# A change to a kernel

A Trainium2 kernel in raw Bass. Each change is traced through the code before it is run; then its result is given, and at the end why.

## The inputs

From the reference program:

~~~python
kernel_name = 'mk_seq_preln_d1_jaxref_r8_724a04'
_drawn_inputs = setup_inputs
def setup_inputs(seed: int=0):
    np.random.seed(seed)
    _w = jnp.asarray
    def _L0_attn_setup():
        import jax, jax.numpy as jnp
        import numpy as np
        B, S, D, H = (4, 1024, 128, 16)
        HD = D // H
        def elu_feature_map(x):
            return jax.nn.elu(x) + 1.0
        key = jax.random.key(seed)
        k1, k2, k3 = jax.random.split(key, 3)
        x = jax.random.normal(k1, (B, S, D), dtype=jnp.float32)
        w_qkv = jax.random.normal(k2, (3 * D, D), dtype=jnp.float32) * D ** (-0.5)
        w_out = jax.random.normal(k3, (D, D), dtype=jnp.float32) * D ** (-0.5)
        return {'x': x, 'w_qkv': w_qkv, 'w_out': w_out}
    _L0_attn_in = _L0_attn_setup()
    def _L0_ffn_setup():
        import jax, jax.numpy as jnp
        import numpy as np
        import math
        B, S, H, I, E = (4, 256, 128, 512, 8)
        TOP_K = 2
        CAPACITY_FACTOR = 1.25
        key = jax.random.key(seed)
        k1, k2, k3, k4, k5 = jax.random.split(key, 5)
        x = jax.random.normal(k1, (B, S, H), dtype=jnp.float32)
        W_router = jax.random.normal(k2, (E, H), dtype=jnp.float32) * (1.0 / math.sqrt(H))
        b_router = jnp.zeros((E,), dtype=jnp.float32)
        experts_inter = jax.random.normal(k3, (E, H, I), dtype=jnp.float32) * 0.02
        experts_out = jax.random.normal(k4, (E, I, H), dtype=jnp.float32) * 0.02
        return {'x': x, 'W_router': W_router, 'b_router': b_router, 'experts_inter': experts_inter, 'experts_out': experts_out}
    _L0_ffn_in = _L0_ffn_setup()
    _d = {'L0_attn_x': _L0_attn_in['x'], 'L0_attn_w_qkv': _L0_attn_in['w_qkv'], 'L0_attn_w_out': _L0_attn_in['w_out'], 'L0_ffn_W_router': _L0_ffn_in['W_router'], 'L0_ffn_b_router': _L0_ffn_in['b_router'], 'L0_ffn_experts_inter': _L0_ffn_in['experts_inter'], 'L0_ffn_experts_out': _L0_ffn_in['experts_out']}
    _x0 = _d['L0_attn_x']
    _d['L0_attn_x'] = jax.random.normal(jax.random.fold_in(jax.random.key(seed), 1), (8, 1024, 128), dtype=_x0.dtype)
    del _x0
    return _d
def setup_inputs(seed=0):
    import zlib
    import numpy as np
    out = dict(_drawn_inputs(seed))
    spreads = {'L0_ffn_b_router': (0.0, 0.8)}
    factors = {'L0_ffn_experts_inter': 2.682}
    for name, (base, spread) in spreads.items():
        noise = np.random.default_rng([zlib.crc32(name.encode()), seed]).standard_normal(out[name].shape)
        drawn = base * np.exp(spread * noise) if base else spread * noise
        out[name] = jnp.asarray(drawn.astype(out[name].dtype))
    for name, factor in factors.items():
        out[name] = (out[name] * factor).astype(out[name].dtype)
    return out
~~~

## The kernel

This version passes the check below. Parts that the changes do not touch are left out, as marked.

~~~python
from contextlib import ExitStack
import concourse.bass as bass
from concourse import mybir
F32 = mybir.dt.float32
BF16 = mybir.dt.bfloat16
I32 = mybir.dt.int32
U32 = mybir.dt.uint32
ALU = mybir.AluOpType
ACT = mybir.ActivationFunctionType
AX = mybir.AxisListType
P = 128
HEADS = 16
TOP = 2
LN_EPS = 1e-5
NORM_MIN = 1e-6
ON_QUEUE = 16
FAR = 16384.0
class Seq:
    def __init__(self, n, parity, half):
        self.n, self.u, self.half = n, parity, half
    @staticmethod
    def fixed(n):
        return Seq(n, n % 2, n // 2)
    def shift(self, k):
        if isinstance(self.n, int):
            return Seq.fixed(self.n + k)
        v = self.u + k
        return Seq(self.n + k, v % 2, self.half + v // 2)
def wait(eng, sem, value, most=None):
    if isinstance(value, int):
        if most is not None:
            value = min(value, most)
        if value <= 0:
            return
    eng.wait_ge(sem, value)
class Chain:
    def __init__(self, eng, sem, per):
        self.eng, self.sem, self.per = eng, sem, per
    def begin(self, b):
        self.base, self.j = b.n * self.per, 0
    def link(self, ins):
        self.j += 1
        assert self.j <= self.per
        ins.then_inc(self.sem, 1)
        self.eng.wait_ge(self.sem, self.base + self.j)
    def end(self):
        assert self.j == self.per, (self.j, self.per)
def moe_layer(nc, x, w_qkv, w_out, w_router, b_router, w_inter, w_exp_out, out):
    NB, S, D = x.shape
    E, _, I = w_inter.shape
    TILES = S // P
    CH = 2
    TC = TILES // CH
    HD = D // HEADS
    CAP = -(-NB * S * 5 // (E * 4))
    ET = CAP // P
    PAIR = 2
    NCH = ET // PAIR
    IB = I // P
    PAY = D + E + 1
    ON = D + HEADS
# ... lines 62 to 65 left out
    places = nc.dram_tensor("places", [E * CAP, PAY], F32).ap()
    places_v = places.rearrange("(e p t) c -> e p (t c)", e=E, p=P)
    w2_v = w_exp_out.rearrange("e (c p) h -> e p c h", p=P)
    with ExitStack() as ctx:
        def sb(name, shape, dt=F32):
            return ctx.enter_context(nc.sbuf_tensor(name, shape, dt))
        def sem(name):
            return ctx.enter_context(nc.semaphore(name))
        bank = [ctx.enter_context(nc.psum_tensor(f"bank{i}", [P, 512], F32)) for i in range(8)]
        ident = sb("ident", [P, P])
        ident_bf = sb("ident_bf", [P, P], BF16)
        before = sb("before", [P, P], BF16)
# ... lines 78 to 124 left out
        place_k = sb("place_k", [P, TOP, TILES, E])
        mask_bf = sb("mask_bf", [P, TILES, E], BF16)
        seen = sb("seen", [P, E], F32)
        seen_bf = sb("seen_bf", [P, E], BF16)
        choice = sb("choice", [P, TOP, TILES])
        spot = sb("spot", [P, 2, TOP, TILES], I32)
        rows = sb("rows", [P, 2, ET, PAY])
        w1 = sb("w1", [P, 2, I])
        w2 = sb("w2", [P, 2, IB, D])
        rt_t = sb("rt_t", [P, 2, PAIR * P])
        hid = sb("hid", [P, 2, IB, PAIR * P])
        yo = sb("yo", [P, 2, ET, D])
        w_in, wr_in = sem("w_in"), sem("wr_in")
        x_in = [sem(f"x_in{u}") for u in range(2)]
        const_z, const_done, payload_ids = sem("const_z"), sem("const_done"), sem("payload_ids")
        empty_set, empty_stored = sem("empty_set"), sem("empty_stored")
        ones_set = sem("ones_set")
        wr_summed, wr_sum_kept = sem("wr_summed"), sem("wr_sum_kept")
        w_turned, w_kept = sem("w_turned"), sem("w_kept")
        n_chain, var1, ln1_log, root1, ln1_ready, xn_ready = (
# ... lines 145 to 161 left out
        logits_made, logits_kept, c_chain, shifted, exps, mask_ready = (
            sem(s) for s in ("logits_made", "logits_kept", "c_chain", "shifted", "exps", "mask_ready"))
        d_chain, places_read, offset_chain = sem("d_chain"), sem("places_read"), sem("offset_chain")
        pool_going = sem("pool_going")
        pos_made, spots_ready = sem("pos_made"), sem("spots_ready")
        sent = [sem(f"sent{u}") for u in range(2)]
        rows_in = [sem(f"rows_in{u}") for u in range(2)]
        w1_in = [sem(f"w1_in{u}") for u in range(2)]
        w2_in = [sem(f"w2_in{u}") for u in range(2)]
        r_turned, rt_ready, h_made, h_act, h_dve, e_made, yo_ready = (
            sem(s) for s in ("r_turned", "rt_ready", "h_made", "h_act", "h_dve", "e_made", "yo_ready"))
        added = [sem(f"added{u}") for u in range(2)]
        b_t0, b_t1, b_k, b_q, b_g, b_o0, b_o1, b_y = bank
        o_bank = [b_o0, b_o1]
        b_t = [b_t0, b_t1]
        GT0, KV0 = 160, 320
        POS0 = TILES * E
        LOOP = (3, 7)
        def run(eng, step):
            for t in range(-1, LOOP[0]):
                step(Seq.fixed(t) if t >= 0 else None, t)
            with eng.Fori(0, (LOOP[1] - LOOP[0]) // 2) as i:
                for k in range(2):
                    step(Seq(i * 2 + (LOOP[0] + k), (LOOP[0] + k) % 2, i + (LOOP[0] + k) // 2), LOOP[0] + k)
            for t in range(LOOP[1], NB + 2):
                step(Seq.fixed(t), t)
        def stages(b, t):
            def at(k):
                if not 0 <= t - k < NB:
                    return None
                return Seq.fixed(t - k) if b is None else b.shift(-k)
            return at(-1), at(0), at(1), at(2)
        def run_pairs(eng, pair):
            pair([Seq.fixed(0), Seq.fixed(1)])
            with eng.Fori(1, E // 2) as i:
                pair([Seq(i * 2, 0, i), Seq(i * 2 + 1, 1, i)])
        def run_experts(eng, expert):
            run_pairs(eng, lambda pair: [expert(e) for e in pair])
        block = ctx.enter_context(nc.Block())
        @block.sync
        def _(sp):
            def load_x(b):
                wait(sp, x_in[b.u], b.half * ON_QUEUE)
                sp.dma_start(xs[:, b.n].rearrange("p t d -> p (t d)"), x_v[b.n]).then_inc(x_in[b.u], ON_QUEUE)
            load_x(Seq.fixed(0))
            sp.dma_start(w_raw[:, 0:3, :], w_qkv.rearrange("(c p) d -> p c d", p=P)).then_inc(w_in, ON_QUEUE)
            sp.dma_start(w_raw[:, 3, :], w_out).then_inc(w_in, ON_QUEUE)
            sp.dma_start(wr_raw[:], w_router).then_inc(w_in, ON_QUEUE)
            sp.dma_start(bias_e[:], b_router.rearrange("(a e) -> a e", a=1).to_broadcast([P, E])).then_inc(wr_in, ON_QUEUE)
            load_x(Seq.fixed(1))
            sp.wait_ge(empty_set, 2)
            for e in range(E):
                sp.dma_start(places_v[e], empty[:].rearrange("p t c -> p (t c)")).then_inc(empty_stored, ON_QUEUE)
            with sp.Fori(1, NB // 2) as i:
                for u in range(2):
                    load_x(Seq(i * 2 + u, u, i))
            def load_expert(e):
                wait(sp, e_made, (e.half - 1) * 2 * NCH + (e.u + 1) * NCH)
                wait(sp, added[e.u], e.half * ET * ON_QUEUE)
                sp.dma_start(rows[:, e.u].rearrange("p t c -> p (t c)"), places_v[e.n]).then_inc(rows_in[e.u], ON_QUEUE)
                sp.dma_start(w1[:, e.u], w_inter[e.n]).then_inc(w1_in[e.u], ON_QUEUE)
                sp.dma_start(w2[:, e.u], w2_v[e.n]).then_inc(w2_in[e.u], ON_QUEUE)
            with sp.Fori(0, NB // 2) as i:
                for u in range(2):
                    sp.wait_ge(x1_ready, (i * 2 + u) * CH + CH)
                    sp.dma_start(out_v[i * 2 + u], x1[:, u].rearrange("p t d -> p (t d)")).then_inc(x1_stored[u], ON_QUEUE)
            for u in range(2):
                sp.wait_ge(sent[u], NB // 2 * TILES * TOP * ON_QUEUE)
            for u in range(2):
                load_expert(Seq.fixed(u))
            with sp.Fori(1, E // 2) as i:
                for u in range(2):
                    load_expert(Seq(i * 2 + u, u, i))
        @block.gpsimd
        def _(pool):
            g = nc.gpsimd
            g.memset(ident[:], 0.0).then_inc(const_z, 1)
            g.memset(before[:], 1.0).then_inc(const_z, 1)
            g.memset(head_mask[:], 1.0).then_inc(const_z, 1)
            g.memset(head_sel[:], 1.0).then_inc(const_z, 1)
            g.memset(ones_bf[:], 1.0).then_inc(const_done, 1)
            g.memset(ones_f[:], 1.0).then_inc(const_done, 1)
            pool.wait_ge(const_z, 4)
            g.affine_select(out=ident[:], in_=ident[:], compare_op=ALU.not_equal, fill=1.0, base=0,
                            pattern=[[-1, P]], channel_multiplier=1).then_inc(const_done, 1)
# ... lines 247 to 250 left out
            g.affine_select(out=head_sel[:], in_=head_sel[:], compare_op=ALU.is_ge, fill=0.0, base=0,
                            pattern=[[-HD, HEADS]], channel_multiplier=1).then_inc(const_z, 1)
            pool.wait_ge(const_z, 6)
            g.affine_select(out=head_mask[:], in_=head_mask[:], compare_op=ALU.is_ge, fill=0.0, base=HD - 1,
                            pattern=[[HD, HEADS], [0, HD]], channel_multiplier=-1).then_inc(const_done, 1)
            g.affine_select(out=head_sel[:], in_=head_sel[:], compare_op=ALU.is_ge, fill=0.0, base=HD - 1,
                            pattern=[[HD, HEADS]], channel_multiplier=-1).then_inc(const_done, 1)
            g.iota(number_e[:], pattern=[[0, TILES], [1, E]], base=0, channel_multiplier=0,
                   allow_small_or_imprecise_dtypes=True).then_inc(const_done, 1)
            g.iota(base_e[:], pattern=[[0, TILES], [CAP, E]], base=int(FAR), channel_multiplier=0,
                   allow_small_or_imprecise_dtypes=True).then_inc(const_done, 1)
            for u in range(2):
                g.iota(pay[:, u, :, D + E].bitcast(I32), pattern=[[1, TILES]], base=(u - 2) * S,
                       channel_multiplier=TILES).then_inc(payload_ids, 1)
            def send(b):
                for t in range(TILES):
                    for k in range(TOP):
                        if t == 0 and k == 0:
                            pool.wait_ge(empty_stored, E * ON_QUEUE)
                            pool.wait_ge(pay_x, b.n + 1)
                            pool.wait_ge(spots_ready, b.n + 1)
                            pool.sem_inc(pool_going, 1)
                        g.indirect_dma_start(
                            out=places, out_offset=bass.IndirectOffsetOnAxis(ap=spot[:, b.u, k, t:t + 1], axis=0),
                            in_=pay[:, b.u, t, :], in_offset=None, bounds_check=E * CAP - 1,
                            oob_is_err=False).then_inc(sent[b.u], ON_QUEUE)
            with pool.Fori(0, NB // 2) as i:
                for u in range(2):
                    send(Seq(i * 2 + u, u, i))
            def add(e):
                if e.u == 1:
                    pool.wait_ge(added[0], (e.half + 1) * (ET * ON_QUEUE))
                else:
                    pool.wait_ge(added[1], e.half * (ET * ON_QUEUE))
                for m in range(NCH):
                    for stored in x1_stored:
                        pool.wait_ge(stored, NB // 2 * ON_QUEUE)
                    pool.wait_ge(yo_ready, e.n * NCH + (m + 1))
                    pool.sem_inc(pool_going, 1)
                    for k in range(PAIR):
                        t = m * PAIR + k
                        g.indirect_dma_start(
                            out=out_rows,
                            out_offset=bass.IndirectOffsetOnAxis(ap=rows[:, e.u, t, D + E:PAY].bitcast(I32), axis=0),
                            in_=yo[:, e.u, t, :], in_offset=None, bounds_check=NB * S - 1, oob_is_err=False,
                            compute_op=ALU.add).then_inc(added[e.u], ON_QUEUE)
            run_experts(pool, add)
            for u in range(2):
                pool.wait_ge(added[u], E // 2 * ET * ON_QUEUE)
        @block.tensor
        def _(pe):
# ... lines 302 to 304 left out
            for c in range(4):
                turn(b_t0[:, c * P:(c + 1) * P], w_raw[:, c, :], ident[:])
            turn(b_t1[:, 0:E], wr_raw[:], ident[0:E, 0:E]).then_inc(w_turned, 1)
            def step(b, t):
                n_, a, bb, c_ = stages(b, t)
                def turn_x(c):
                    if c == 0:
                        pe.wait_ge(xn_ready, a.n + 1)
                    wait(pe, ot_ready[c], a.n - 1)
                    for k in range(TC):
                        ins = turn(b_t[c][:, k * P:(k + 1) * P], xn[:, a.u, c * TC + k, 0:D], ident[:])
                    ins.then_inc(x_turned[c], 1)
                def make_kv():
                    pe.wait_ge(gt_kept, bb.n + 1)
                    mm(b_g[:, KV0:KV0 + P], gt_sb[:], w_t[:, 2, :], start=True, stop=True).then_inc(kv_made, 1)
                def make_kq(c):
                    pe.wait_ge(xt_ready[c], a.n + 1)
                    wait(pe, phik_ready, a.n * CH + c)
                    for k in range(TC):
                        ins = mm(b_k[:, k * P:(k + 1) * P], xt[:, c, k * P:(k + 1) * P], w_t[:, 1, :],
                                 start=True, stop=True)
                    ins.then_inc(k_made, 1)
                    wait(pe, phiq_ready, a.n * CH + c)
                    mm(b_q[:], w_t[:, 0, :], xt[:, c, :], start=True, stop=True).then_inc(q_made, 1)
                def positions():
                    pe.wait_ge(mask_ready, c_.n + 1)
                    pos = b_y[:, POS0:2 * POS0].rearrange("p (t e) -> p t e", e=E)
                    mm(pos, ones_bf[:], seen_bf[:].rearrange("p (a e) -> p a e", a=1).to_broadcast([P, TILES, E]),
                       start=True, stop=False)
                    for j in range(TILES):
                        m = mask_bf[:, j:j + 1, :]
                        if j < TILES - 1:
                            mm(pos[:, j + 1:, :], ident_bf[:], m.to_broadcast([P, TILES - 1 - j, E]),
                               start=False, stop=False)
                        ins = mm(pos, before[:], m.to_broadcast([P, TILES, E]), start=False, stop=(j == TILES - 1))
                    ins.then_inc(pos_made, 1)
                def make_o(c):
                    if c == 0:
                        pe.wait_ge(kvn_ready, bb.n + 1)
                        pe.wait_ge(phiq_ready, bb.n * CH + CH)
                    wait(pe, o_ready, bb.n * CH + c)
                    for k in range(TC):
                        ins = mm(o_bank[k // 2][:, (k % 2) * 256:(k % 2) * 256 + ON],
                                 phiqt[:, bb.u, c, k * P:(k + 1) * P], kvn[:], start=True, stop=True)
                    ins.then_inc(o_made, 1)
                def make_g(c):
                    pe.wait_ge(phik_ready, a.n * CH + (c + 1))
                    if c == 0:
                        wait(pe, kvn_ready, a.n)
                    for k in range(TC):
                        ins = mm(b_g[:, 0:D + 1], phik[:, c, k * P:(k + 1) * P], xn[:, a.u, c * TC + k, :],
                                 start=(c == 0 and k == 0), stop=(c == 1 and k == TC - 1))
                    ins.then_inc(g_made if c else g_half, 1)
                def turn_o(c):
                    pe.wait_ge(o_ready, bb.n * CH + (c + 1))
                    wait(pe, xt_ready[c], bb.n + 2, NB)
                    wait(pe, x1t_ready[c], bb.n)
                    for k in range(TC):
                        ins = turn(b_t[c][:, k * P:(k + 1) * P], on[:, c, k * P:(k + 1) * P], ident[:])
                    ins.then_inc(o_turned[c], 1)
                def turn_x1(c):
                    pe.wait_ge(x1_ready, c_.n * CH + CH)
                    wait(pe, xt_ready[c], c_.n + 3, NB)
                    for k in range(TC):
                        ins = turn(b_t[c][:, k * P:(k + 1) * P], x1[:, c_.u, c * TC + k, :], ident[:])
                    ins.then_inc(x1_turned[c], 1)
                def make_y(c):
                    pe.wait_ge(ot_ready[c], bb.n + 1)
                    if c == 0:
                        wait(pe, places_read, bb.n)
                    else:
                        pe.wait_ge(x1_ready, bb.n * CH + 1)
                    for k in range(TC):
                        ins = mm(b_y[:, k * P:(k + 1) * P], ot[:, c, k * P:(k + 1) * P], w_t[:, 3, :],
                                 start=True, stop=True)
                    ins.then_inc(y_made, 1)
                def route(c):
                    pe.wait_ge(x1t_ready[c], c_.n + 1)
                    if c == 0:
                        pe.wait_ge(x1_ready, c_.n * CH + CH)
                        pe.wait_ge(wr_sum_kept, 1)
                    for k in range(TC):
                        j = c * TC + k
                        ins = mm(b_y[:, j * E:(j + 1) * E], x1t[:, c, k * P:(k + 1) * P], wr_t[:],
                                 start=True, stop=True)
                    if c == 1:
                        ins.then_inc(logits_made, 1)
# ... lines 392 to 418 left out
                    make_y(0)
                    make_y(1)
                if a:
                    pe.wait_ge(g_kept, a.n + 1)
                    turn(b_g[:, GT0:GT0 + P], g_sb[:, 0:D], ident[:]).then_inc(g_turned, 1)
            pe.wait_ge(w_kept, 1)
            mm(b_y[:, 0:E], ones_f[:], wr_t[:], start=True, stop=True).then_inc(wr_summed, 1)
            run(pe, step)
            pe.wait_ge(spots_ready, NB)
            def expert(e):
                def turn_rows(m):
                    if m == 0:
                        pe.wait_ge(rows_in[e.u], (e.half + 1) * ON_QUEUE)
                    wait(pe, rt_ready, e.n * NCH + (m - 1))
                    for k in range(PAIR):
                        ins = turn(bank[(e.u * NCH + m) % 2][:, k * P:(k + 1) * P],
                                   rows[:, e.u, m * PAIR + k, 0:D], ident[:])
                    ins.then_inc(r_turned, 1)
                def hidden(m):
                    if m == 0:
                        pe.wait_ge(w1_in[e.u], (e.half + 1) * ON_QUEUE)
                    pe.wait_ge(rt_ready, e.n * NCH + (m + 1))
                    v = (e.u * NCH + m) % 2
                    for i in range(IB):
                        ins = mm(bank[2 + 2 * v + i // 2][:, (i % 2) * 256:(i % 2) * 256 + PAIR * P],
                                 w1[:, e.u, i * P:(i + 1) * P], rt_t[:, v, :], start=True, stop=True)
                    ins.then_inc(h_made, 1)
                def expert_out(m):
                    if m == 0:
                        pe.wait_ge(w2_in[e.u], (e.half + 1) * ON_QUEUE)
                    pe.wait_ge(h_act, e.n * NCH + (m + 1))
                    pe.wait_ge(h_dve, e.n * NCH + (m + 1))
                    wait(pe, yo_ready, e.n * NCH + (m - 1))
                    v = (e.u * NCH + m) % 2
                    for k in range(PAIR):
                        for i in range(IB):
                            ins = mm(bank[6 + v][:, k * P:(k + 1) * P], hid[:, v, i, k * P:(k + 1) * P],
                                     w2[:, e.u, i, :], start=(i == 0), stop=(i == IB - 1))
                    ins.then_inc(e_made, 1)
                return turn_rows, hidden, expert_out
            def pair(experts):
                chunks = [(expert(e), m) for e in experts for m in range(NCH)]
                for j, ((turn_rows, hidden, expert_out), m) in enumerate(chunks):
                    if j == 0:
                        turn_rows(m)
                    if j + 1 < len(chunks):
                        chunks[j + 1][0][0](chunks[j + 1][1])
                    hidden(m)
                    if j:
                        chunks[j - 1][0][2](chunks[j - 1][1])
                expert_out(m)
            run_pairs(pe, pair)
        @block.scalar
        def _(act):
            f = nc.scalar.activation
            def step(b, t):
                n_, a, bb, c_ = stages(b, t)
                def keep_xt(c):
                    act.wait_ge(x_turned[c], a.n + 1)
                    wait(act, q_made, (a.n - 1) * CH + (c + 1))
                    nc.scalar.copy(xt[:, c, :], b_t[c][:]).then_inc(xt_ready[c], 1)
                def exps_kq(c):
                    for made, relu, ready, src, dst in (
                            (k_made, k_relu, phik_ready, b_k, kx), (q_made, q_relu, phiq_ready, b_q, qx)):
                        act.wait_ge(made, a.n * CH + (c + 1))
                        wait(act, ready, (a.n - 1) * CH + (c + 1))
                        f(dst[:, c, :], src[:], ACT.Relu, scale=-1.0).then_inc(relu, 1)
                    for relu, done, dst in ((k_relu, k_exp, kx), (q_relu, q_exp, qx)):
                        act.wait_ge(relu, a.n * CH + (c + 1))
                        f(dst[:, c, :], dst[:, c, :], ACT.Exp, scale=-1.0).then_inc(done, 1)
                def keep_ot(c):
                    act.wait_ge(o_turned[c], bb.n + 1)
                    wait(act, y_made, (bb.n - 1) * CH + (c + 1))
                    nc.scalar.copy(ot[:, c, :], b_t[c][:]).then_inc(ot_ready[c], 1)
                def keep_x1t(c):
                    act.wait_ge(x1_turned[c], c_.n + 1)
                    wait(act, logits_made, c_.n)
                    nc.scalar.copy(x1t[:, c, :], b_t[c][:]).then_inc(x1t_ready[c], 1)
                def rough_root(s, ln, var, log, root):
                    act.wait_ge(var, s.n + 1)
                    f(ln[:, 5, :], ln[:, 4, :], ACT.Ln).then_inc(log, 1)
                    act.wait_ge(log, s.n + 1)
                    f(ln[:, 6, :], ln[:, 5, :], ACT.Exp, scale=-0.5).then_inc(root, 1)
                def first_norm(tiles):
                    if tiles[0] == 0:
                        act.wait_ge(ln1_ready, n_.n + 1)
                        wait(act, g_made, n_.n - 1)
                    for j in tiles:
                        ins = f(xn[:, n_.u, j, 0:D], xs[:, n_.n, j, :], ACT.Identity,
                                bias=ln1[:, 9, j:j + 1], scale=ln1[:, 8, j:j + 1])
                    if tiles[-1] == TILES - 1:
                        ins.then_inc(xn_ready, 1)
                def payload(tiles):
                    if tiles[0] == 0:
                        act.wait_ge(ln2_ready, c_.n + 1)
                        wait(act, sent[c_.u], c_.half * (TILES * TOP * ON_QUEUE))
                    for j in tiles:
                        ins = f(pay[:, c_.u, j, 0:D], x1[:, c_.u, j, :], ACT.Identity,
                                bias=ln2[:, c_.u, 9, j:j + 1], scale=ln2[:, c_.u, 8, j:j + 1])
                    if tiles[-1] == TILES - 1:
                        ins.then_inc(pay_x, 1)
# ... lines 520 to 529 left out
                if c_:
                    act.wait_ge(shifted, c_.n + 1)
                    f(expo[:], expo[:], ACT.Exp).then_inc(exps, 1)
                    payload(range(TC, TILES))
# ... lines 534 to 537 left out
                if a:
                    act.wait_ge(g_made, a.n + 1)
                    wait(act, kvn_ready, a.n)
                    nc.scalar.copy(g_sb[:], b_g[:, 0:D + 1]).then_inc(g_kept, 1)
                if bb:
                    keep_ot(1)
                if n_:
                    first_norm(range(0, TILES))
                if a:
                    act.wait_ge(g_turned, a.n + 1)
                    nc.scalar.copy(gt_sb[:], b_g[:, GT0:GT0 + P]).then_inc(gt_kept, 1)
                if bb:
                    rough_root(bb, ln2[:, bb.u], var2, ln2_log, root2)
            nc.scalar.preload_act_table_set("natural_log_exp_and_others")
            run(act, step)
            def expert(e):
                for m in range(NCH):
                    v = (e.u * NCH + m) % 2
                    act.wait_ge(r_turned, e.n * NCH + (m + 1))
                    wait(act, h_made, e.n * NCH + (m - 1))
                    nc.scalar.copy(rt_t[:, v, :], bank[v][:, 0:PAIR * P]).then_inc(rt_ready, 1)
                    act.wait_ge(h_made, e.n * NCH + (m + 1))
                    wait(act, e_made, e.n * NCH + (m - 1))
                    f(hid[:, v, 0:2, :].rearrange("p i n -> p (i n)"), bank[2 + 2 * v][:], ACT.Relu).then_inc(h_act, 1)
            run_experts(act, expert)
        @block.vector
        def _(dve):
            v = nc.vector
            v.memset(empty[:], 0.0).then_inc(empty_set, 1)
            dve.wait_ge(empty_set, 1)
            v.memset(empty[:, :, D + E].bitcast(I32), NB * S).then_inc(empty_set, 1)
            v.memset(xn[:, :, :, D:D + 1], 1.0)
            v.memset(seen[:], 0.0)
            v.memset(seen_bf[:], 0.0).then_inc(ones_set, 1)
            nch, bch, och = Chain(dve, n_chain, 7), Chain(dve, b_chain, 7), Chain(dve, o_chain, 2 * CH)
            cch, dch, fch = Chain(dve, c_chain, 8), Chain(dve, d_chain, 4), Chain(dve, offset_chain, 2)
            def spread(ch, st, ln, var):
                v.tensor_tensor(ln[:, 0, :], st[:, :, 1], st[:, :, 4], ALU.add)
                v.tensor_tensor(ln[:, 1, :], st[:, :, 1], st[:, :, 4], ALU.subtract)
                ch.link(v.tensor_tensor(ln[:, 3, :], st[:, :, 2], st[:, :, 5], ALU.add))
                v.tensor_scalar(ln[:, 2, :], ln[:, 0, :], 0.5, None, ALU.mult)
                ch.link(v.tensor_tensor(ln[:, 1, :], ln[:, 1, :], ln[:, 1, :], ALU.mult))
                ch.link(v.scalar_tensor_tensor(out=ln[:, 3, :], in0=ln[:, 1, :], scalar=D / 4.0, in1=ln[:, 3, :],
                                               op0=ALU.mult, op1=ALU.add))
                v.tensor_scalar(ln[:, 4, :], ln[:, 3, :], 1.0 / D, LN_EPS, ALU.mult, ALU.add).then_inc(var, 1)
            def newton(ch, ln):
                ch.link(v.tensor_tensor(ln[:, 7, :], ln[:, 6, :], ln[:, 6, :], ALU.mult))
                ch.link(v.scalar_tensor_tensor(out=ln[:, 7, :], in0=ln[:, 7, :], scalar=-0.5, in1=ln[:, 4, :],
                                               op0=ALU.mult, op1=ALU.mult))
                ch.link(v.scalar_tensor_tensor(out=ln[:, 8, :], in0=ln[:, 7, :], scalar=1.5, in1=ln[:, 6, :],
                                               op0=ALU.add, op1=ALU.mult))
            def step(b, t):
# ... lines 590 to 606 left out
                def feature_map(c):
                    dve.wait_ge(k_exp, a.n * CH + (c + 1))
                    wait(dve, g_made if c else g_half, a.n)
                    v.scalar_tensor_tensor(out=phik[:, c, :], in0=b_k[:], scalar=0.0, in1=kx[:, c, :],
                                           op0=ALU.max, op1=ALU.add).then_inc(phik_ready, 1)
                    dve.wait_ge(q_exp, a.n * CH + (c + 1))
                    wait(dve, o_made, (a.n - 1) * CH)
                    v.scalar_tensor_tensor(out=phiqt[:, a.u, c, :], in0=b_q[:], scalar=0.0, in1=qx[:, c, :],
                                           op0=ALU.max, op1=ALU.add).then_inc(phiq_ready, 1)
                def mask_kv():
                    dve.wait_ge(kv_made, bb.n + 1)
                    wait(dve, o_made, bb.n * CH)
                    v.tensor_tensor(kvn[:, 0:D], b_g[:, KV0:KV0 + P], head_mask[:].rearrange("p h j -> p (h j)"),
                                    ALU.mult)
                    v.tensor_scalar(kvn[:, D:ON], head_sel[:], g_sb[:, D:D + 1], None, ALU.mult).then_inc(kvn_ready, 1)
                def residual(c):
                    dve.wait_ge(y_made, bb.n * CH + (c + 1))
                    if c == 0:
                        wait(dve, x1_stored[bb.u], bb.half * ON_QUEUE)
                        wait(dve, pay_x, bb.n - 1)
                    half = x1[:, bb.u, c * TC:(c + 1) * TC, :]
                    v.tensor_tensor(half, b_y[:].rearrange("p (t d) -> p t d", d=D),
                                    xs[:, bb.n, c * TC:(c + 1) * TC, :], ALU.add).then_inc(x1_ready, 1)
                    dve.wait_ge(x1_ready, bb.n * CH + (c + 1))
                    for k in range(TC):
# ... lines 632 to 635 left out
                def scale_and_shift(s, ch, ln, root, ready):
                    dve.wait_ge(root, s.n + 1)
                    newton(ch, ln)
                    ch.end()
                    v.scalar_tensor_tensor(out=ln[:, 9, :], in0=ln[:, 2, :], scalar=-1.0, in1=ln[:, 8, :],
                                           op0=ALU.mult, op1=ALU.mult).then_inc(ready, 1)
                def bcast_e(m):
                    return m[:].rearrange("p (a e) -> p a e", a=1).to_broadcast([P, TILES, E])
                def wide(m):
                    return m.rearrange("p (t a) -> p t a", a=1).to_broadcast([P, TILES, E])
                def router_offset():
                    ln = ln2[:, bb.u]
                    dve.wait_ge(ln2_ready, bb.n + 1)
                    fch.begin(bb)
                    fch.link(v.tensor_tensor(offset[:], wide(ln[:, 9, :]), bcast_e(wr_sum), ALU.mult))
                    fch.link(v.tensor_tensor(offset[:], offset[:], bcast_e(bias_e), ALU.add))
                    fch.end()
# ... lines 653 to 673 left out
                def weigh():
# ... lines 675 to 679 left out
                    v.scalar_tensor_tensor(out=mask_bf[:], in0=weight[:], scalar=0.0, in1=either[:],
                                           op0=ALU.is_gt, op1=ALU.mult).then_inc(mask_ready, 1)
                    dve.wait_ge(mask_ready, c_.n + 1)
                    wait(dve, sent[c_.u], c_.half * (TILES * TOP * ON_QUEUE))
                    v.tensor_scalar(pay[:, c_.u, :, D + E].bitcast(I32), pay[:, c_.u, :, D + E].bitcast(I32),
                                    2 * S, None, ALU.add)
# ... lines 686 to 690 left out
                def find_places():
# ... lines 692 to 695 left out
                    dch.link(v.tensor_scalar(over[:], pos, float(CAP), FAR, ALU.is_ge, ALU.mult))
                    v.tensor_tensor(place[:], pos, base_m[:], ALU.add).then_inc(places_read, 1)
                    dve.wait_ge(places_read, c_.n + 1)
                    dch.link(v.tensor_tensor(place[:], place[:], over[:], ALU.add))
# ... lines 700 to 707 left out
                if n_:
                    nch.begin(n_)
                    dve.wait_ge(x_in[n_.u], (n_.half + 1) * ON_QUEUE)
                    for k in range(TILES):
                        ins = v.bn_stats(st1[:, k, :], xs[:, n_.n, k, :])
# ... lines 713 to 740 left out
            v.tensor_copy(wr_t[:], b_t1[:, 0:E])
            dve.wait_ge(const_done, 8)
            dve.wait_ge(wr_in, ON_QUEUE)
            dve.wait_ge(payload_ids, 2)
            dve.wait_ge(ones_set, 1)
            v.tensor_copy(ident_bf[:], ident[:]).then_inc(w_kept, 1)
            dve.wait_ge(wr_summed, 1)
            v.tensor_copy(wr_sum[:], b_y[:, 0:E]).then_inc(wr_sum_kept, 1)
            run(dve, step)
            def expert(e):
                for m in range(NCH):
                    w = (e.u * NCH + m) % 2
                    dve.wait_ge(h_made, e.n * NCH + (m + 1))
                    wait(dve, e_made, e.n * NCH + (m - 1))
                    v.tensor_scalar(hid[:, w, 2:4, :].rearrange("p i n -> p (i n)"), bank[3 + 2 * w][:], 0.0, None,
                                    ALU.max).then_inc(h_dve, 1)
                    dve.wait_ge(e_made, e.n * NCH + (m + 1))
                    if m == 0:
                        wait(dve, added[e.u], e.half * (ET * ON_QUEUE))
                    for k in range(PAIR):
                        j = m * PAIR + k
                        ins = v.tensor_scalar(yo[:, e.u, j, :], bank[6 + w][:, k * P:(k + 1) * P],
                                              rows[:, e.u, j, bass.ds(e.n + D, 1)], None, ALU.mult)
                    ins.then_inc(yo_ready, 1)
            run_experts(dve, expert)
_INS = ["L0_attn_x", "L0_attn_w_qkv", "L0_attn_w_out", "L0_ffn_W_router", "L0_ffn_b_router",
        "L0_ffn_experts_inter", "L0_ffn_experts_out"]
_OUTS = [((8, 1024, 128), "float32")]
def kernel(**inputs):
    import numpy as _np
    import concourse.bacc as _bacc
    from concourse import mybir as _mybir
    from concourse.bass_utils import run_bass_kernel_spmd as _run
    nc = _bacc.Bacc("TRN2", target_bir_lowering=False, num_devices=1)
    arrays, args = {}, []
    for name in _INS:
        a = _np.ascontiguousarray(inputs[name])
        arrays[f"in_{name}_dram"] = a
        args.append(nc.dram_tensor(f"in_{name}_dram", a.shape, _mybir.dt.from_np(a.dtype), kind="ExternalInput").ap())
    for i, (shape, dtype) in enumerate(_OUTS):
        dt = _mybir.dt.from_np(_np.dtype(dtype))
        args.append(nc.dram_tensor(f"out_{i}_dram", shape, dt, kind="ExternalOutput").ap())
# ... lines 783 to 787 left out
~~~

## The check

Each version is built for the chip and then run in the instruction-level simulator with its race detector on. The run must end, and the outputs must be finite and agree with the reference within bounds. A version can fail by a data race, a semaphore race, a deadlock, NaN or inf, wrong values, a read of memory that it has not written, or a refusal by the build. The simulator fills memory that was never written with NaN and refuses most reads of bytes that still belong to an earlier tile.

## Change 1, to the kernel above

~~~diff
--- before.py
+++ after.py
@@ -2,6 +2,7 @@
 import concourse.bass as bass
 from concourse import mybir
 F32 = mybir.dt.float32
+F32R = mybir.dt.float32r
 BF16 = mybir.dt.bfloat16
 I32 = mybir.dt.int32
 U32 = mybir.dt.uint32
@@ -131,8 +132,11 @@
         rows = sb("rows", [P, 2, ET, PAY])
         w1 = sb("w1", [P, 2, I])
         w2 = sb("w2", [P, 2, IB, D])
-        rt_t = sb("rt_t", [P, 2, PAIR * P])
-        hid = sb("hid", [P, 2, IB, PAIR * P])
+        w1_hl = [sb(f"w1_{h}", [P, 2, I], F32R) for h in ("hi", "lo")]
+        w2_hl = [sb(f"w2_{h}", [P, 2, IB, D], F32R) for h in ("hi", "lo")]
+        rt_hl = [sb(f"rt_{h}", [P, 2, PAIR * P], F32R) for h in ("hi", "lo")]
+        hid_hl = [sb(f"hid_{h}", [P, 2, IB, PAIR * P], F32R) for h in ("hi", "lo")]
+        yt = sb("yt", [P, 2, PAIR * P])
         yo = sb("yo", [P, 2, ET, D])
         w_in, wr_in = sem("w_in"), sem("wr_in")
         x_in = [sem(f"x_in{u}") for u in range(2)]
@@ -168,8 +172,10 @@
         rows_in = [sem(f"rows_in{u}") for u in range(2)]
         w1_in = [sem(f"w1_in{u}") for u in range(2)]
         w2_in = [sem(f"w2_in{u}") for u in range(2)]
-        r_turned, rt_ready, h_made, h_act, h_dve, e_made, yo_ready = (
-            sem(s) for s in ("r_turned", "rt_ready", "h_made", "h_act", "h_dve", "e_made", "yo_ready"))
+        w_hi_ready, w_lo_ready, r_turned, rt_hi_ready, rt_lo_ready = (
+            sem(s) for s in ("w_hi_ready", "w_lo_ready", "r_turned", "rt_hi_ready", "rt_lo_ready"))
+        h_made, h_hi_ready, h_lo_ready, e_made, yt_ready, y_turned, yo_ready = (
+            sem(s) for s in ("h_made", "h_hi_ready", "h_lo_ready", "e_made", "yt_ready", "y_turned", "yo_ready"))
         added = [sem(f"added{u}") for u in range(2)]
         b_t0, b_t1, b_k, b_q, b_g, b_o0, b_o1, b_y = bank
         o_bank = [b_o0, b_o1]
@@ -191,12 +197,43 @@
                     return None
                 return Seq.fixed(t - k) if b is None else b.shift(-k)
             return at(-1), at(0), at(1), at(2)
-        def run_pairs(eng, pair):
-            pair([Seq.fixed(0), Seq.fixed(1)])
-            with eng.Fori(1, E // 2) as i:
-                pair([Seq(i * 2, 0, i), Seq(i * 2 + 1, 1, i)])
         def run_experts(eng, expert):
-            run_pairs(eng, lambda pair: [expert(e) for e in pair])
+            def fixed(n):
+                return Seq.fixed(n) if 0 <= n < E else None
+            for n in (0, 1):
+                expert(fixed(n - 1), fixed(n), fixed(n + 1))
+            with eng.Fori(1, E // 2 - 1) as i:
+                for u in range(2):
+                    e = Seq(i * 2 + u, u, i)
+                    expert(e.shift(-1), e, e.shift(1))
+            for n in (E - 2, E - 1):
+                expert(fixed(n - 1), fixed(n), fixed(n + 1))
+        def walk(before, e, after, split, rows, hidden, late, last):
+            chunks = {m: (e, m) for m in range(NCH)}
+            for k in (1, 2):
+                if before:
+                    chunks[-k] = (before, NCH - k)
+            if after:
+                chunks[NCH] = (after, 0)
+            if not before:
+                split(e)
+                rows(e, 0)
+            for m in range(NCH):
+                if m + 1 in chunks:
+                    rows(*chunks[m + 1])
+                hidden(e, m)
+                if m - 2 in chunks:
+                    last(*chunks[m - 2])
+                if m - 1 in chunks:
+                    late(*chunks[m - 1])
+                if m == 1 and after:
+                    split(after)
+            if not after:
+                last(*chunks[NCH - 2])
+                late(e, NCH - 1)
+                last(e, NCH - 1)
+        def chunk(e, m):
+            return e.n * NCH + m, (e.u * NCH + m) % 2
         block = ctx.enter_context(nc.Block())
         @block.sync
         def _(sp):
@@ -215,12 +252,15 @@
             with sp.Fori(1, NB // 2) as i:
                 for u in range(2):
                     load_x(Seq(i * 2 + u, u, i))
-            def load_expert(e):
-                wait(sp, e_made, (e.half - 1) * 2 * NCH + (e.u + 1) * NCH)
+            def load_weights(e):
+                wait(sp, w_lo_ready, (e.half - 1) * 2 + (e.u + 1))
+                sp.dma_start(w1[:, e.u], w_inter[e.n]).then_inc(w1_in[e.u], ON_QUEUE)
+                sp.dma_start(w2[:, e.u], w2_v[e.n]).then_inc(w2_in[e.u], ON_QUEUE)
+            def load_rows(e):
                 wait(sp, added[e.u], e.half * ET * ON_QUEUE)
                 sp.dma_start(rows[:, e.u].rearrange("p t c -> p (t c)"), places_v[e.n]).then_inc(rows_in[e.u], ON_QUEUE)
-                sp.dma_start(w1[:, e.u], w_inter[e.n]).then_inc(w1_in[e.u], ON_QUEUE)
-                sp.dma_start(w2[:, e.u], w2_v[e.n]).then_inc(w2_in[e.u], ON_QUEUE)
+            for u in range(2):
+                load_weights(Seq.fixed(u))
             with sp.Fori(0, NB // 2) as i:
                 for u in range(2):
                     sp.wait_ge(x1_ready, (i * 2 + u) * CH + CH)
@@ -228,10 +268,11 @@
             for u in range(2):
                 sp.wait_ge(sent[u], NB // 2 * TILES * TOP * ON_QUEUE)
             for u in range(2):
-                load_expert(Seq.fixed(u))
+                load_rows(Seq.fixed(u))
             with sp.Fori(1, E // 2) as i:
                 for u in range(2):
-                    load_expert(Seq(i * 2 + u, u, i))
+                    load_weights(Seq(i * 2 + u, u, i))
+                    load_rows(Seq(i * 2 + u, u, i))
         @block.gpsimd
         def _(pool):
             g = nc.gpsimd
@@ -277,11 +318,9 @@
             with pool.Fori(0, NB // 2) as i:
                 for u in range(2):
                     send(Seq(i * 2 + u, u, i))
-            def add(e):
-                if e.u == 1:
-                    pool.wait_ge(added[0], (e.half + 1) * (ET * ON_QUEUE))
-                else:
-                    pool.wait_ge(added[1], e.half * (ET * ON_QUEUE))
+            def add(before, e, after):
+                if before:
+                    pool.wait_ge(added[before.u], (before.half + 1) * (ET * ON_QUEUE))
                 for m in range(NCH):
                     for stored in x1_stored:
                         pool.wait_ge(stored, NB // 2 * ON_QUEUE)
@@ -425,49 +464,44 @@
             mm(b_y[:, 0:E], ones_f[:], wr_t[:], start=True, stop=True).then_inc(wr_summed, 1)
             run(pe, step)
             pe.wait_ge(spots_ready, NB)
-            def expert(e):
-                def turn_rows(m):
-                    if m == 0:
-                        pe.wait_ge(rows_in[e.u], (e.half + 1) * ON_QUEUE)
-                    wait(pe, rt_ready, e.n * NCH + (m - 1))
-                    for k in range(PAIR):
-                        ins = turn(bank[(e.u * NCH + m) % 2][:, k * P:(k + 1) * P],
-                                   rows[:, e.u, m * PAIR + k, 0:D], ident[:])
-                    ins.then_inc(r_turned, 1)
-                def hidden(m):
-                    if m == 0:
-                        pe.wait_ge(w1_in[e.u], (e.half + 1) * ON_QUEUE)
-                    pe.wait_ge(rt_ready, e.n * NCH + (m + 1))
-                    v = (e.u * NCH + m) % 2
-                    for i in range(IB):
-                        ins = mm(bank[2 + 2 * v + i // 2][:, (i % 2) * 256:(i % 2) * 256 + PAIR * P],
-                                 w1[:, e.u, i * P:(i + 1) * P], rt_t[:, v, :], start=True, stop=True)
-                    ins.then_inc(h_made, 1)
-                def expert_out(m):
-                    if m == 0:
-                        pe.wait_ge(w2_in[e.u], (e.half + 1) * ON_QUEUE)
-                    pe.wait_ge(h_act, e.n * NCH + (m + 1))
-                    pe.wait_ge(h_dve, e.n * NCH + (m + 1))
-                    wait(pe, yo_ready, e.n * NCH + (m - 1))
-                    v = (e.u * NCH + m) % 2
-                    for k in range(PAIR):
-                        for i in range(IB):
-                            ins = mm(bank[6 + v][:, k * P:(k + 1) * P], hid[:, v, i, k * P:(k + 1) * P],
-                                     w2[:, e.u, i, :], start=(i == 0), stop=(i == IB - 1))
-                    ins.then_inc(e_made, 1)
-                return turn_rows, hidden, expert_out
-            def pair(experts):
-                chunks = [(expert(e), m) for e in experts for m in range(NCH)]
-                for j, ((turn_rows, hidden, expert_out), m) in enumerate(chunks):
-                    if j == 0:
-                        turn_rows(m)
-                    if j + 1 < len(chunks):
-                        chunks[j + 1][0][0](chunks[j + 1][1])
-                    hidden(m)
-                    if j:
-                        chunks[j - 1][0][2](chunks[j - 1][1])
-                expert_out(m)
-            run_pairs(pe, pair)
+            def products(out, weights, moving):
+                terms = [(w[a], x[b]) for w, x in zip(weights, moving) for a, b in ((0, 0), (0, 1), (1, 0))]
+                for j, (w, x) in enumerate(terms):
+                    ins = mm(out, w, x, start=(j == 0), stop=(j == len(terms) - 1))
+                return ins
+            def turn_rows(e, m):
+                c, v = chunk(e, m)
+                if m == 0:
+                    pe.wait_ge(rows_in[e.u], (e.half + 1) * ON_QUEUE)
+                wait(pe, rt_lo_ready, c - 1)
+                for k in range(PAIR):
+                    ins = turn(bank[v][:, k * P:(k + 1) * P], rows[:, e.u, m * PAIR + k, 0:D], ident[:])
+                ins.then_inc(r_turned, 1)
+            def hidden(e, m):
+                c, v = chunk(e, m)
+                if m == 0:
+                    pe.wait_ge(w_lo_ready, e.n + 1)
+                pe.wait_ge(rt_lo_ready, c + 1)
+                for i in range(IB):
+                    ins = products(bank[2 + 2 * v + i // 2][:, (i % 2) * 256:(i % 2) * 256 + PAIR * P],
+                                   [[w[:, e.u, i * P:(i + 1) * P] for w in w1_hl]], [[r[:, v, :] for r in rt_hl]])
+                    if i % 2:
+                        ins.then_inc(h_made, 1)
+            def expert_out(e, m):
+                c, v = chunk(e, m)
+                pe.wait_ge(h_lo_ready, c * 2 + 2)
+                wait(pe, yo_ready, c - 1)
+                products(bank[6 + v][:, 0:PAIR * P],
+                         [[w[:, e.u, i, :] for w in w2_hl] for i in range(IB)],
+                         [[h[:, v, i, :] for h in hid_hl] for i in range(IB)]).then_inc(e_made, 1)
+            def turn_y(e, m):
+                c, v = chunk(e, m)
+                pe.wait_ge(yt_ready, c + 1)
+                for k in range(PAIR):
+                    ins = turn(bank[6 + v][:, 256 + k * P:256 + (k + 1) * P], yt[:, v, k * P:(k + 1) * P], ident[:])
+                ins.then_inc(y_turned, 1)
+            run_experts(pe, lambda before, e, after: walk(
+                before, e, after, lambda e: None, turn_rows, hidden, expert_out, turn_y))
         @block.scalar
         def _(act):
             f = nc.scalar.activation
@@ -550,16 +584,33 @@
                     rough_root(bb, ln2[:, bb.u], var2, ln2_log, root2)
             nc.scalar.preload_act_table_set("natural_log_exp_and_others")
             run(act, step)
-            def expert(e):
-                for m in range(NCH):
-                    v = (e.u * NCH + m) % 2
-                    act.wait_ge(r_turned, e.n * NCH + (m + 1))
-                    wait(act, h_made, e.n * NCH + (m - 1))
-                    nc.scalar.copy(rt_t[:, v, :], bank[v][:, 0:PAIR * P]).then_inc(rt_ready, 1)
-                    act.wait_ge(h_made, e.n * NCH + (m + 1))
-                    wait(act, e_made, e.n * NCH + (m - 1))
-                    f(hid[:, v, 0:2, :].rearrange("p i n -> p (i n)"), bank[2 + 2 * v][:], ACT.Relu).then_inc(h_act, 1)
-            run_experts(act, expert)
+            def split_weights(e):
+                wait(act, e_made, (e.n - 1) * NCH)
+                act.wait_ge(w1_in[e.u], (e.half + 1) * ON_QUEUE)
+                act.wait_ge(w2_in[e.u], (e.half + 1) * ON_QUEUE)
+                nc.scalar.copy(w1_hl[0][:, e.u], w1[:, e.u])
+                nc.scalar.copy(w2_hl[0][:, e.u].rearrange("p i d -> p (i d)"),
+                               w2[:, e.u].rearrange("p i d -> p (i d)")).then_inc(w_hi_ready, 1)
+            def split_rows(e, m):
+                c, v = chunk(e, m)
+                act.wait_ge(r_turned, c + 1)
+                wait(act, h_made, c * 2 - 2)
+                nc.scalar.copy(rt_hl[0][:, v, :], bank[v][:, 0:PAIR * P]).then_inc(rt_hi_ready, 1)
+            def relu(e, m):
+                c, v = chunk(e, m)
+                for h in range(2):
+                    act.wait_ge(h_made, c * 2 + h + 1)
+                    if h == 0:
+                        wait(act, e_made, c - 1)
+                    f(hid_hl[0][:, v, 2 * h:2 * h + 2, :].rearrange("p i n -> p (i n)"), bank[2 + 2 * v + h][:],
+                      ACT.Relu).then_inc(h_hi_ready, 1)
+            def keep_yt(e, m):
+                c, v = chunk(e, m)
+                act.wait_ge(e_made, c + 1)
+                wait(act, y_turned, c - 1)
+                nc.scalar.copy(yt[:, v, :], bank[6 + v][:, 0:PAIR * P]).then_inc(yt_ready, 1)
+            run_experts(act, lambda before, e, after: walk(
+                before, e, after, split_weights, split_rows, relu, keep_yt, lambda e, m: None))
         @block.vector
         def _(dve):
             v = nc.vector
@@ -747,22 +798,35 @@
             dve.wait_ge(wr_summed, 1)
             v.tensor_copy(wr_sum[:], b_y[:, 0:E]).then_inc(wr_sum_kept, 1)
             run(dve, step)
-            def expert(e):
-                for m in range(NCH):
-                    w = (e.u * NCH + m) % 2
-                    dve.wait_ge(h_made, e.n * NCH + (m + 1))
-                    wait(dve, e_made, e.n * NCH + (m - 1))
-                    v.tensor_scalar(hid[:, w, 2:4, :].rearrange("p i n -> p (i n)"), bank[3 + 2 * w][:], 0.0, None,
-                                    ALU.max).then_inc(h_dve, 1)
-                    dve.wait_ge(e_made, e.n * NCH + (m + 1))
-                    if m == 0:
-                        wait(dve, added[e.u], e.half * (ET * ON_QUEUE))
-                    for k in range(PAIR):
-                        j = m * PAIR + k
-                        ins = v.tensor_scalar(yo[:, e.u, j, :], bank[6 + w][:, k * P:(k + 1) * P],
-                                              rows[:, e.u, j, bass.ds(e.n + D, 1)], None, ALU.mult)
-                    ins.then_inc(yo_ready, 1)
-            run_experts(dve, expert)
+            def low(out, x, hi):
+                return v.tensor_tensor(out, x, hi.bitcast(F32), ALU.subtract)
+            def split_weights(e):
+                dve.wait_ge(w_hi_ready, e.n + 1)
+                low(w1_hl[1][:, e.u], w1[:, e.u], w1_hl[0][:, e.u])
+                low(w2_hl[1][:, e.u], w2[:, e.u], w2_hl[0][:, e.u]).then_inc(w_lo_ready, 1)
+            def split_rows(e, m):
+                c, w = chunk(e, m)
+                dve.wait_ge(rt_hi_ready, c + 1)
+                low(rt_hl[1][:, w, :], bank[w][:, 0:PAIR * P], rt_hl[0][:, w, :]).then_inc(rt_lo_ready, 1)
+            def relu(e, m):
+                c, w = chunk(e, m)
+                for h in range(2):
+                    dve.wait_ge(h_hi_ready, c * 2 + h + 1)
+                    hi, lo = (x[:, w, 2 * h:2 * h + 2, :].rearrange("p i n -> p (i n)") for x in hid_hl)
+                    v.scalar_tensor_tensor(out=lo, in0=bank[2 + 2 * w + h][:], scalar=0.0, in1=hi.bitcast(F32),
+                                           op0=ALU.max, op1=ALU.subtract).then_inc(h_lo_ready, 1)
+            def weigh_out(e, m):
+                c, w = chunk(e, m)
+                dve.wait_ge(y_turned, c + 1)
+                if m == 0:
+                    wait(dve, added[e.u], e.half * (ET * ON_QUEUE))
+                for k in range(PAIR):
+                    j = m * PAIR + k
+                    ins = v.tensor_scalar(yo[:, e.u, j, :], bank[6 + w][:, 256 + k * P:256 + (k + 1) * P],
+                                          rows[:, e.u, j, bass.ds(e.n + D, 1)], None, ALU.mult)
+                ins.then_inc(yo_ready, 1)
+            run_experts(dve, lambda before, e, after: walk(
+                before, e, after, split_weights, split_rows, relu, lambda e, m: None, weigh_out))
 _INS = ["L0_attn_x", "L0_attn_w_qkv", "L0_attn_w_out", "L0_ffn_W_router", "L0_ffn_b_router",
         "L0_ffn_experts_inter", "L0_ffn_experts_out"]
 _OUTS = [((8, 1024, 128), "float32")]
~~~

### Trace

1. The hunks in order.
- F32R dtype name.
- `rt_t` and `hid` go; `w1_hl`, `w2_hl`, `rt_hl`, `hid_hl` (hi/lo, F32R) and `yt` [P,2,256] arrive.
- Semaphores: `rt_ready`, `h_act`, `h_dve` go; `w_hi_ready`, `w_lo_ready`, `rt_hi_ready`, `rt_lo_ready`, `h_hi_ready`, `h_lo_ready`, `yt_ready`, `y_turned` arrive.
- `run_pairs` goes; `run_experts` now calls `expert` with (before, e, after), and `walk` and `chunk` arrive.
- Sync: weights load separately and earlier; rows load on `added` alone.
- Pool: `add` takes `before`.
- PE: three-term products, transposed expert output in bank 6+v columns 0:256, turned back into 256:512.
- ACT and DVE: split, relu, `keep_yt`, `weigh_out`.

2. Sizes. CAP=1280, ET=10, NCH=5, PAIR*P=256, IB=4. Growth per partition: w1 pair 8 KiB, w2 pair 8, rt +2, hid +8, yt 2, so 28 KiB. The total cannot be formed, since lines 78 to 124 are left out. The visible large ones (rows 10960 B, yo 10240 B, and xs about 32 KiB) suggest no crowding against the roughly 208 KiB that the Trainium skill (SBUF) leaves usable.

3. Expert order. `fixed` gives 0 and 1, `Fori(1, 3)` gives 2 to 5, then 6 and 7: eight, each once. With i=1, u=0, `e.shift(-1)` gives v=-1: n=1, parity 1, half i-1=0. Right. With u=1, `shift(1)` gives parity 0, half i+1. Right. `chunk` gives c=5n+m and v=(5u+m)%2, which equals c%2 since 5n has n's parity.

4. Does `walk` call each part once per chunk? At expert 0: split(0), rows(0); m=0: rows 1, hidden 0; m=1: rows 2, hidden 1, late 0, split(1); m=2: rows 3, hidden 2, last 0, late 1; m=4: rows of expert 1 chunk 0, hidden 4, last 2, late 3. Expert 1, m=0: last(before,3), late(before,4); m=1: last(before,4), late(1,0). Expert 7 closes with last 3, late 4, last 4. Nothing is skipped or doubled. All three engines use the same stream: at global c, rows c+1, hidden c, last c-2, late c-1.

5. Banks 0/1. `turn_rows` waits `rt_lo_ready` for c-1: chunks to c-2 split. DVE's `low` follows `rt_hi_ready`, so both readers of that bank are finished and the two never read it together. For c=5 the wait is 4. Closed.

6. `rt_hl`. ACT's `wait(act, h_made, c * 2 - 2)`: `h_made` rises at i=1 and i=3, two per chunk, so 2c-2 means hidden through c-2 done. The lo write comes after `rt_hi_ready`, behind that same wait. `hidden` waits `rt_lo_ready` c+1, hence both halves are written.

7. Banks 2 to 5. `hidden(c)` has lost any direct wait on relu(c-2). Can it overwrite a bank still being read? In iteration c-1 the PE ran `expert_out(c-2)`, which waited `h_lo_ready` for (c-2)*2+2, and each lo follows its hi. That closes it. Within a chunk, ACT reads bank 2+2v after the count 2c+1 while PE fills 3+2v: different banks. DVE reads bank h only after ACT has finished it.

8. `hid_hl`. ACT at h=0 waits `e_made` c-1, so `expert_out(c-2)` is complete before overwriting; lo is ordered behind `h_hi_ready`. `expert_out(c)` waits 2c+2.

9. Banks 6/7 hold two things now: output in 0:256, turned output in 256:512. `turn_y(c)` waits `yt_ready` c+1, so ACT has finished reading. DVE reads after `y_turned` c+1. The PE's next write of the same bank is `expert_out(c+2)`, which waits `yo_ready` c+1, covering `weigh_out(c)`. ACT's read of chunk c+2 follows `e_made`, which follows that wait. No ACT/DVE/PE overlap remains. The transposes also clear has_written over the bank, but the 12-term group has ended and the next one starts with `start=(j == 0)`. `yt` slot v is rewritten after `y_turned` c-1. Closed.

10. Accumulation in a hidden bank: the i=1 group starts after the i=0 group finished, so clearing bits loses nothing; data stay (the Trainium skill, PSUM: bits, not data).

11. Weight buffers. `split_weights(e)` runs at m=1 of e-1 and waits `e_made` at (n-1)*5: for e=2 that is 5, expert 0's last `expert_out`, issued by PE in m=0 of expert 1. Earlier hidden matmuls completed before it, as the skill's TensorE page states that MATMULs complete in order. Raw w1/w2: `load_weights(2)` waits `w_lo_ready` 1, e=3 waits 2, e=4 waits 3; DVE lo is the last reader and follows ACT. The increments ride on the second of two instructions; ACT and DVE queues are strict FIFO on the Trainium skill's PSUM page.

12. Rows. `load_rows(e)` dropped its `e_made` wait. Expert 2 waits `added[0]` 160; each add follows `yo_ready`, hence `weigh_out`, hence `y_turned`, hence all `turn_rows` of expert 0. The row-id reads belong to those same finished DMAs. The `sent` wait still precedes the first row load. Closed.

13. Deadlock question. SP order is weights 2, rows 2, weights 3, rows 3, weights 4. Weights 3 sit behind expert 0's adds; ACT needs them at m=1 of expert 2, while expert 0's last `weigh_out` ran at m=1 of expert 1. Rows 3 need expert 1's adds; its last `weigh_out` precedes split(3) on DVE, and `turn_rows(3,0)` comes at m=4 of expert 2. Weights 4 need only these. For the steady state at c: `turn_y(c-2)` needs `keep_yt(c-2)`, ACT's iteration c-1, which needs `expert_out(c-2)`, PE's iteration c-1. `expert_out(c-1)` needs relu(c-1) and `weigh_out(c-3)`, both DVE iteration c-1, the latter fed by `turn_y(c-3)` earlier on PE. Every edge goes backward; no cycle.

14. Pool: expert 1 waits `added[0]` 160, expert 2 `added[1]` 160, expert 3 `added[0]` 320: the former thresholds. No later increment of a parity can arrive before its waiters' conditions hold.

15. Operands. Both matmul operands are F32R, written by ACT copies/activations or DVE arithmetic with F32R outputs; PSUM output is F32 and one bank. DVE `low` has one PSUM input, and `bitcast(F32)` only re-reads the bytes. `mm` and `turn` themselves are defined in left-out lines 302 to 304. The Trainium skill does not say how F32R rounds.

16. Values. hi+lo reconstructs x, and the three products omit only lo·lo. Hidden is w1ᵀ·rt as before. `expert_out` is w2[:,i,:]ᵀ·hid[:,i,:], giving [D, 256 tokens] summed over i; two 128-wide transposes restore [token, D], weighted by column D+n of its own expert, since `weigh_out` receives `before` with its n. DVE relu lo is max(x,0)-hi. Consistent.

17. Weighing. No fault emerged. The riskiest access is the shared bank 6+v, closed by `wait(pe, yo_ready, c - 1)` and `pe.wait_ge(yt_ready, c + 1)`. What remains is the unseen space total and builder rules for F32R. The forecast is that it passes.

Verdict before the run: it passes the check (chance of passing: 82 in 100).

### Result

The version passed the check.

## Why change 1 passed

A near version failed with a data race:

~~~text
PsumBankConflict: PSUM bank conflict (core 0): PE WRITE(bank6) and the earlier DVE READ(bank6) both use PSUM bank 6, partitions 0-31, and nothing orders them: the earlier instruction is DVE instruction #793 and engine PE is only synchronized with DVE instructions through #791.
[cut]
~~~

From that version to this one:

~~~diff
--- before.py
+++ after.py
@@ -491,4 +491,5 @@
                 c, v = chunk(e, m)
                 pe.wait_ge(h_lo_ready, c * 2 + 2)
+                wait(pe, yo_ready, c - 1)
                 products(bank[6 + v][:, 0:PAIR * P],
                          [[w[:, e.u, i, :] for w in w2_hl] for i in range(IB)],
@@ -497,5 +498,4 @@
                 c, v = chunk(e, m)
                 pe.wait_ge(yt_ready, c + 1)
-                wait(pe, yo_ready, c - 1)
                 for k in range(PAIR):
                     ins = turn(bank[6 + v][:, 256 + k * P:256 + (k + 1) * P], yt[:, v, k * P:(k + 1) * P], ident[:])
~~~

The tightest place is bank 6+v. `expert_out` writes columns 0:256, ACT copies them to `yt`, `turn_y` writes columns 256:512, and DVE's `weigh_out` reads those. The columns are disjoint, but the Trainium skill (PSUM) sets the rule: a PE write and a DVE read on one bank and quadrant collide whatever the columns, and the message applies the same rule.

The next PE write to the bank after `turn_y(c-2)` is `expert_out(c)`. There `wait(pe, yo_ready, c - 1)` needs `weigh_out` of chunks 0 to c-2 finished. `pe.wait_ge(h_lo_ready, c * 2 + 2)` alone does not give this: on DVE `relu(c)` is issued just before `weigh_out(c-2)`, so PE is ordered only up to that relu.

The near version had the `yo_ready` wait in `turn_y`, after `expert_out` had already written. Its message fits: PE is synchronized through #791, likely the second relu operation, while #793 is likely a `weigh_out` read of bank 6 for the chunk two earlier. The message does not name the chunk. With the wait in `expert_out`, `turn_y(c)` needs none of its own, since it follows `expert_out(c)` on PE.

The trace in hindsight. The forecast was right. Step 9 decided it: `expert_out(c+2)` waits `yo_ready` c+1, which covers `weigh_out(c)`.

Step 7 is false in "has lost any direct wait on relu(c-2)": the old `hidden` waited only on `w1_in` and `rt_ready`, so there was none to lose; its closing by `expert_out(c-2)` holds.

Step 11 rested partly on a guess: strict FIFO queues are taken to mean that an increment on the second instruction covers the first. Step 15's "DVE `low` has one PSUM input" holds only for `split_rows`; in `split_weights` both inputs are in SBUF, which breaks no rule. Step 15 left `mm` and `turn` unseen, and step 2 the space total. The pass settles the build's acceptance of the space and F32R operands, and the simulator's ordering; a chip run is not run.

To carry over. When one PSUM bank comes to hold both a matmul output and a later transpose of it, check that the wait for the last reader stands before the first write of the next round, not before the second, even if the columns are disjoint. A wait on another result of the reading engine covers, of that engine's own reads, only those issued up to it.
